# A change to a kernel

A Trainium2 kernel in raw Bass. Each change is traced through the code before it is run; then its result is given, and at the end why.

## The inputs

From the reference program:

~~~python
kernel_name = 'mk_adaln_d2_jaxref_r8_912b45'
~~~

The reference program's inputs, by name, type and shape:

~~~text
L0_attn_x: float32 [2, 2048, 128]
L0_attn_Wq: float32 [128, 128]
L0_attn_Wk: float32 [128, 128]
L0_attn_Wv: float32 [128, 128]
L0_ffn_w_gate: float32 [352, 128]
L0_ffn_w_up: float32 [352, 128]
L0_ffn_w_down: float32 [128, 352]
L0_c: float32 [2, 128]
L0_wmod: float32 [128, 768]
L1_attn_qk: float32 [128, 128]
L1_attn_ov: float32 [128, 128]
L1_ffn_gate_w: float32 [8, 128]
L1_ffn_lb_bias: float32 [8]
L1_ffn_expert_gate_w: float32 [8, 64, 128]
L1_ffn_expert_up_w: float32 [8, 64, 128]
L1_ffn_expert_down_w: float32 [8, 128, 64]
L1_ffn_shared_gate_w: float32 [128, 128]
L1_ffn_shared_up_w: float32 [128, 128]
L1_ffn_shared_down_w: float32 [128, 128]
L1_c: float32 [2, 128]
L1_wmod: float32 [128, 768]
~~~

## The kernel

This version passes the check below. Parts that the changes do not touch are left out, as marked.

~~~python
from contextlib import ExitStack
import concourse.bass as bass
import numpy as np
from concourse import mybir
P = 128
BATCH, SEQ, D = 2, 2048, 128
TILES = SEQ // P
GROUP = 4
GROUPS = TILES // GROUP
BANK = 512
INNER = 352
BLOCK = 16
EXPERTS, EI, SI = 8, 64, 128
# ... lines 14 to 16 left out
K_SIZE = [min(P, INNER - k * P) for k in range(K_TILES)]
LN_EPS = 1e-5
BIG = 1e30
ROUND = 1.5 * 2.0 ** 22
TIES_DOWN = 1.0 - 2.0 ** -22
EXPONENT = 0x7F800000
ODD = V_W = P + 1
ALU = mybir.AluOpType
ACT = mybir.ActivationFunctionType
AX = mybir.AxisListType
F32, BF16, I32 = mybir.dt.float32, mybir.dt.bfloat16, mybir.dt.int32
F32R = mybir.dt.float32r
def score_chunks(layer, i):
    w = (i + 1) * P
    chunks = [(c, min(BANK, w - c)) for c in range(0, w, BANK)]
# ... lines 32 to 40 stand in the diff
    total, out = 0, {}
    for layer in range(2):
        for i in range(TILES):
            out[layer, i] = total
            total += lists(layer, i)
    return out, total
SCORES_BEFORE, SCORES = before(lambda l, i: len(score_chunks(l, i)))
TURNS_BEFORE, TURNS = before(lambda l, i: len(turn_chunks(l, i)))
SLOTS = 2 * TILES
FFN_LAG, DOWN_LAG = 6, 8
WAITS_AT_HEAD = {FFN_LAG: 11, TILES + 1: 8, TILES + 5: 10}
def group_at(slot, first):
    g, off = divmod(slot - first, GROUP)
    return g if off == 0 and 0 <= g < GROUPS else None
def early_group(slot, first):
# ... lines 56 to 64 left out
NEXT_SLOT = SLOTS - GROUP
# ... lines 66 to 74 left out
def turn_order(batch):
    order = []
    for s in range(SLOTS):
        order += input_turns(batch, s)
        for c in range(len(turn_chunks(*divmod(s, TILES)))):
            order.append(("probs", s, c))
# ... lines 81 to 86 left out
for _s in range(SLOTS + 2):
# ... lines 88 to 92 left out
ROPE_SUMS = 2 * (GROUPS - 1)
NORM_GROUPS = (2 * GROUPS, 2 * GROUPS, GROUPS)
parts_before, MAX_PARTS = before(lambda l, i: len(score_chunks(l, i)) if len(score_chunks(l, i)) > 1 else 0)
def build(nc, x, cos, sin, wq, wk, wv, w_gate, w_up, w_down, c0, wmod0, qk, ov, gate_w, lb_bias,
          e_gate, e_up, e_down, s_gate, s_up, s_down, c1, wmod1, out):
    ctx = ExitStack()
    with ctx:
        def sb(name, shape, dt=F32):
            return ctx.enter_context(nc.sbuf_tensor(name, shape, dt))
        def sem(name):
            return ctx.enter_context(nc.semaphore(name))
        x_sb = sb("x_sb", [P, BATCH * TILES, P])
        rope_cos = sb("rope_cos", [P, SEQ])
        rope_sin = sb("rope_sin", [P, SEQ])
        RAW = ["c", "wq", "wk", "wv", "gate_w"]
# ... lines 108 to 113 stand in the diff
        fp4_s = sb("fp4_s", [P, 3, FP4_BLOCKS])
        ov_raw = sb("ov_raw", [P, P])
        wqT, wqrT, wkT, wkrT = (sb(n, [P, P]) for n in ("wqT", "wqrT", "wkT", "wkrT"))
        wv_g = sb("wv_g", [P, BATCH, P])
        qk_sb = sb("qk_sb", [P, P])
        ov_g = sb("ov_g", [P, BATCH, P])
        w_guT = sb("w_guT", [P, 2 * INNER])
        w_dg = sb("w_dg", [P, BATCH, K_TILES, P])
        router_T = sb("router_T", [P, EXPERTS])
        lb_row = sb("lb_row", [P, EXPERTS])
        silu_c = sb("silu_c", [P, 2 * BATCH])
        mod_row = sb("mod_row", [P, BATCH, 2, P])
        ga1_row = sb("ga1_row", [P, BATCH, P])
        COLUMNS = ((0, 0), (0, 1), (1, 0), (1, 1), (1, 3), (1, 4), (1, 5), (0, 2), (0, 5))
        GB1, GA0, GB0 = 6, 7, 8
        mod_col = sb("mod_col", [P, BATCH, len(COLUMNS)])
        ident = sb("ident", [P, P])
        ident_b = sb("ident_b", [P, P], BF16)
        ones = sb("ones", [P, P])
        mask0 = sb("mask0", [P, P + 2], BF16)
        mask1 = sb("mask1", [P, P], BF16)
# ... lines 135 to 154 left out
        rope_t = sb("rope_t", [P, 4, BANK])
        v_sb = sb("v_sb", [P, TILES, V_W])
        probs = sb("probs", [P, 2, SEQ])
        probsT = sb("probsT", [P, 4, BANK])
        fp4_q = probs[:, 0, 0:FP4_W]
        fp4_d = probs[:, 1, 0:BATCH * INNER].rearrange("p (b n) -> p b n", b=BATCH)
        silu_cb = probsT[:, 0, :].rearrange("p (n d) -> p n d", d=P)
        wmod_sb = hT_all[:, 2 * FP4_W:2 * FP4_W + 12 * P].rearrange("p (l n) -> p l n", l=2)
        up_t, low_t = hT[:, 2 * BANK:3 * BANK], hT[:, 3 * BANK:4 * BANK]
# ... lines 164 to 167 left out
        qa = sb("qa", [P, BANK])
        qp = sb("qp", [P, BANK])
        ha = sb("ha", [P, INNER])
        hp = sb("hp", [P, INNER])
        qs = sb("qs", [P, 3, BANK // BLOCK])
# ... lines 173 to 184 left out
        unselT = v_sb[:].rearrange("p t n -> p (t n)")[:, 0:SEQ].bitcast(BF16)
# ... lines 186 to 189 left out
        moe_s, moe_y = (probs[:, 0, n * 2 * BANK:(n + 1) * 2 * BANK].rearrange("p (k n) -> p k n", n=BANK)
                        for n in range(2))
        moe_h = probs[:, 1, :].rearrange("p (k n) -> p k n", n=BANK)
        moe_h_parts = [t[:].rearrange("p (k n) -> p k n", n=BANK) for t in k_parts]
        moe_in = q_parts[0][:].rearrange("p (k part n) -> p k part n", part=2, n=BANK)
        moe_w = [t[:, 0:3 * UNITS * P] for t in h_parts]
        DOWN_AT = 2 * UNITS * P
        ps = ctx.enter_context(nc.psum_tensor("ps", [P, 8 * BANK], F32))
        def bank(n, a=0, b=BANK, rows=P):
            return ps[0:rows, n * BANK + a:n * BANK + b]
        TURN, OUT_AT, GATE, UP = 4, 5, 6, 7
        DOWN = slice(2 * P, 3 * P)
        SUMS = bank(7, 3 * P, 3 * P + 2 * EXPERTS)
        x_loaded = sem("x_loaded")
        c_loaded = sem("c_loaded")
        attn_w_loaded = sem("attn_w_loaded")
        layer1_w_loaded = sem("layer1_w_loaded")
        rope_loaded = sem("rope_loaded")
# ... lines 208 to 213 stand in the diff
        zeroed = sem("zeroed")
        setup_act = sem("setup_act")
        setup_dve = sem("setup_dve")
        fp4_scaled = sem("fp4_scaled")
        fp4_rounded = sem("fp4_rounded")
        fp4_gated = sem("fp4_gated")
        setup_pe = sem("setup_pe")
        dve_step = sem("dve_step")
        xn_ready = sem("xn_ready")
        xn0_ready = sem("xn0_ready")
        proj_ready = sem("proj_ready")
        v_proj_ready = sem("v_proj_ready")
        roped = sem("roped")
        q_ready = sem("q_ready")
        q_high = sem("q_high")
# ... lines 229 to 231 left out
        v_ready = sem("v_ready")
# ... lines 233 to 248 left out
        x_attn = sem("x_attn")
# ... lines 250 to 293 left out
        def _(sp):
            for l, c in enumerate((c0, c1)):
                sp.dma_start(raw[2 * l:2 * l + 2, RAW_AT["c"], :], c).then_inc(c_loaded, 16)
            for l, w in enumerate((wmod0, wmod1)):
                sp.dma_start(wmod_sb[:, l, :], w).then_inc(c_loaded, 16)
            for name, w in (("wq", wq), ("wk", wk), ("wv", wv)):
                sp.dma_start(raw[:, RAW_AT[name], :], w).then_inc(attn_w_loaded, 16)
            sp.dma_start(raw[0:EXPERTS, RAW_AT["gate_w"], :], gate_w).then_inc(attn_w_loaded, 16)
            def load_x(b, t, n, loaded):
                sp.dma_start(x_sb[:, b * TILES + t:b * TILES + t + n, :], x_view[:, b, t:t + n]).then_inc(loaded, 16)
            def load_rope(a, z, loaded):
                sp.dma_start(rope_cos[:, a:z], cos[:, a:z]).then_inc(loaded, 16)
                sp.dma_start(rope_sin[:, a:z], sin[:, a:z]).then_inc(loaded, 16)
            load_x(0, 0, TILES // 2, x_first_loaded)
            whole = INNER // P
            for name, w in (("g", w_gate), ("u", w_up)):
                at = fp4_at[name]
                sp.dma_start(fp4_raw[:, at:at + whole * P].rearrange("p (k h) -> p k h", h=P),
                             w[0:whole * P, :].rearrange("(k p) h -> p k h", p=P)).then_inc(fp4_w_loaded, 16)
                sp.dma_start(fp4_raw[0:INNER - whole * P, at + whole * P:at + (whole + 1) * P],
                             w[whole * P:, :]).then_inc(fp4_w_loaded, 16)
            sp.dma_start(fp4_raw[:, fp4_at["d"]:], w_down).then_inc(fp4_w_loaded, 16)
            load_rope(0, BANK, rope_first_loaded)
            load_x(0, TILES // 2, TILES // 2, x_loaded)
            sp.dma_start(qk_sb[:], qk).then_inc(layer1_w_loaded, 16)
            sp.dma_start(ov_raw[:], ov).then_inc(layer1_w_loaded, 16)
# ... lines 320 to 325 stand in the diff
                if n < 2:
                    sp.dma_start(moe_raw[:, at + 1:at + UNITS, :],
                                 pairs.rearrange("(q a) i h -> (a i) q h", a=2)).then_inc(moe_w_loaded, 16)
                else:
                    sp.dma_start(moe_raw[:, at + 1:at + UNITS, :].rearrange("h q (a i) -> h (q a) i", a=2),
                                 pairs.rearrange("e h i -> h e i")).then_inc(moe_w_loaded, 16)
            for b in range(BATCH):
                for g in range(GROUPS):
                    sp.wait_ge(out_ready, b * GROUPS + g + 1)
                    sp.dma_start(out_view[:, bass.ds(b * TILES + g * GROUP, GROUP), :],
                                 x_sb[:, bass.ds(b * TILES + g * GROUP, GROUP), :]).then_inc(out_stored, 16)
            sp.wait_ge(out_stored, 16 * BATCH * GROUPS)
        @block.gpsimd
        def _(pool):
            pool.memset(ident[:], 0.0).then_inc(zeroed, 1)
            for name in ("g", "u"):
                at = fp4_at[name] + (K_TILES - 1) * P
                pool.wait_ge(zeroed, 1 + (name == "u"))
                pool.memset(fp4_raw[K_SIZE[-1]:P, at:at + P], 0.0).then_inc(zeroed, 1)
            pool.wait_ge(zeroed, 3)
            pool.memset(mask0[:], 0.0).then_inc(zeroed, 1)
            pool.memset(mask1[:], 0.0).then_inc(zeroed, 1)
            pool.memset(half[:], -0.5).then_inc(zeroed, 1)
            pool.memset(ones[:], 1.0).then_inc(zeroed, 1)
            pool.memset(v_sb[:, :, P:V_W], 1.0).then_inc(zeroed, 1)
            pool.memset(unpick[:], 0.0).then_inc(zeroed, 1)
            pool.iota(priority[:], pattern=[[-1, EXPERTS]], base=EXPERTS, channel_multiplier=0,
                      allow_small_or_imprecise_dtypes=True).then_inc(zeroed, 1)
            pool.wait_ge(zeroed, 10)
            pool.affine_select(out=ident[:], in_=ident[:], compare_op=ALU.not_equal, fill=1.0, base=0,
                               pattern=[[-1, P]], channel_multiplier=1).then_inc(consts, 1)
            pool.affine_select(out=mask0[:], in_=mask0[:], compare_op=ALU.is_ge, fill=-BIG, base=1,
                               pattern=[[-1, P + 2]], channel_multiplier=1).then_inc(consts, 1)
            pool.affine_select(out=mask1[:], in_=mask1[:], compare_op=ALU.is_ge, fill=-BIG, base=0,
                               pattern=[[-1, P]], channel_multiplier=1).then_inc(consts, 1)
            uv = unpick[:].rearrange("p q (a i) -> p q a i", a=2)
            pool.affine_select(out=uv, in_=uv, compare_op=ALU.not_equal, fill=-BIG, base=0,
                               pattern=[[-2, PAIRS], [-1, 2], [0, EI]], channel_multiplier=1).then_inc(consts, 1)
            pool.wait_ge(consts, 4)
            pool.tensor_copy(ident_b[:], ident[:]).then_inc(consts, 1)
            def first_rsqrt(n):
                pool.wait_ge(var_ready[1], n)
                pool.tensor_tensor(rstd[:, 2, :], veps[:, 2, :], half[:, 0, :], ALU.pow).then_inc(rstd_ready[1], 1)
            def scale_and_shift(kinds, n):
                rows = slice(0, kinds)
                pool.wait_ge(var_ready[0], n)
                if n > 1:
                    pool.wait_ge(shift_ready, n - 1)
                pool.tensor_scalar(minus_mean[:, rows, :], mv[:, rows, :, 0], -1.0, None, ALU.mult)
                pool.tensor_tensor(rstd[:, rows, :], veps[:, rows, :], half[:, rows, :], ALU.pow).then_inc(rstd_ready[0], 1)
                pool.wait_ge(rstd_ready[0], n)
                pool.tensor_tensor(shift[:, rows, :], minus_mean[:, rows, :], rstd[:, rows, :],
# ... lines 378 to 383 stand in the diff
            pool.tensor_tensor(fp4_q, fp4_q, fp4_abs, ALU.subtract).then_inc(fp4_rounded, 1)
            pool.wait_ge(fp4_rounded, 2)
            pool.tensor_tensor(blocks(fp4_q), blocks(fp4_q), fp4_wide(1), ALU.mult).then_inc(fp4_rounded, 1)
            for b in range(BATCH):
                def modulate_1(g):
                    h = xn[:, g, :].rearrange("p (t d) -> p t d", d=P)
                    row = lambda k: mod_row_now[:, k, :].unsqueeze(1).to_broadcast([P, GROUP, P])
                    pool.wait_ge(xn1_ready, b * GROUPS + g + 1)
                    pool.tensor_tensor(h, h, row(1), ALU.mult).then_inc(h_step, 1)
                    pool.wait_ge(h_step, b * 2 * GROUPS + 2 * g + 1)
                    pool.tensor_tensor(h, h, row(0), ALU.add).then_inc(h_step, 1)
                def hq_scaled(n):
                    pool.wait_ge(hq_grid, b * TILES + n + 1)
                    if n >= 2:
                        pool.wait_ge(turned, TURN_AT[b, "hq", n - 2] + 1)
                    pool.tensor_tensor(hq[:, n % 2, :], ha[:], hp[:], ALU.add).then_inc(hq_step, 1)
# ... lines 400 to 403 left out
                    pool.tensor_tensor(blocks, blocks, qh[:, 2, :].unsqueeze(2).to_broadcast(
                        [P, INNER // BLOCK, BLOCK]), ALU.mult).then_inc(hq_ready, 1)
                def xq_scaled(g):
# ... lines 407 to 409 left out
                    pool.tensor_tensor(xq[:], qa[:], qp[:], ALU.add).then_inc(xq_step, 1)
# ... lines 411 to 414 left out
                    pool.tensor_tensor(blocks, blocks, qs[:, 2, :].unsqueeze(2).to_broadcast(
                        [P, GROUP * P // BLOCK, BLOCK]), ALU.mult).then_inc(xq_ready, 1)
                def rope_sum(g, which):
                    total = rope_t[:, 2 * which, :]
                    pool.wait_ge(roped, b * 4 * GROUPS + 4 * g + 2 * which + 2)
                    pool.tensor_tensor(total, total, rope_t[:, 2 * which + 1, :], ALU.add).then_inc(rope_summed, 1)
                def rope_low(g, which):
                    high, low = (t[:, g * BANK:(g + 1) * BANK] for t in (k_parts, q_parts)[which])
                    pool.wait_ge(rope_high, b * ROPE_SUMS + 2 * (g - 1) + which + 1)
                    pool.tensor_tensor(low, rope_t[:, 2 * which, :], high.bitcast(F32), ALU.subtract).then_inc(q_ready, 1)
                def keys_low(g):
                    cols = slice(g * BANK, (g + 1) * BANK)
# ... lines 427 to 429 left out
                for s in range(SLOTS):
# ... lines 431 to 456 left out
        def _(pe):
# ... lines 458 to 462 left out
            for n, (l, chunk) in enumerate(COLUMNS):
                mm = pe.matmul(bank(3, 2 * n, 2 * n + 2), wmod_sb[:, l, chunk * P:(chunk + 1) * P],
                               silu_c[:, 2 * l:2 * l + 2], start=True, stop=True)
            mm.then_inc(setup_pe, 1)
# ... lines 467 to 469 left out
            for b in range(BATCH):
                mm = pe.matmul(bank(2, b * P, (b + 1) * P), silu_cb[:, 2 + b, :], wmod_sb[:, 1, 2 * P:3 * P],
                               start=True, stop=True)
            mm.then_inc(setup_pe, 1)
            def turn_normed(g):
                for t in range(GROUP):
                    mm = pe.transpose(bank(TURN, t * P, (t + 1) * P), xn[:, g, t * P:(t + 1) * P], ident[:])
                mm.then_inc(turned, 1)
            def keep_clock(free_bank, times):
                for _ in range(times):
                    pe.matmul(bank(free_bank), ident_b[:], unpick[:].rearrange("p q n -> p (q n)"), start=True, stop=True)
            def project_0(g, which):
                for dst, w in zip((GATE, UP), ((wkT, wkrT), (wqT, wqrT))[which]):
                    pe.matmul(bank(dst), w[:], hT[:, g * BANK:(g + 1) * BANK], start=True, stop=True).then_inc(proj_ready, 1)
            pe.wait_ge(attn_w_loaded, 16 * 4)
            for n, group in enumerate(SETUP_T):
# ... lines 486 to 503 left out
                for k, src in enumerate(group):
                    mm = pe.transpose(bank(TURN + n % GROUP, k * P, k * P + src.shape[0], src.shape[1]), src,
                                      ident[0:src.shape[0], 0:src.shape[0]])
                mm.then_inc(setup_pe, 1)
            pe.wait_ge(setup_act, 1 + len(SETUP_T))
            def score_products(s, c):
                layer, i = divmod(s, TILES)
                keys = (k_parts, h_parts)[layer]
                start, width = score_chunks(layer, i)[c]
                last = c == len(score_chunks(layer, i)) - 1
                full = width // P * P
                tile = slice(i * P, (i + 1) * P)
                def products(cols, stop):
                    passes = ((0, 0), (0, 1), (1, 0))
                    for n, (q, k) in enumerate(passes):
# ... lines 519 to 532 stand in the diff
                    mm = pe.matmul(bank(UP, t * P, (t + 1) * P), hT[:, (g * GROUP + t) * P:(g * GROUP + t + 1) * P],
                                   weights[:, bass.ds(batch, 1), :].rearrange("p a n -> p (a n)"),
                                   start=True, stop=True)
                mm.then_inc(v_proj_ready, 1)
            def first_values_and_scores(b, batch):
                pe.wait_ge(roped, (b + 1) * 4 * GROUPS + 4)
                project_v_of(batch, 0, wv_g)
                pe.wait_ge(q_ready, (b + 1) * Q_READY + 2)
                score_products(0, 0)
            pe.wait_ge(setup_dve, 3)
            first_values_and_scores(-1, 0)
            for b in range(BATCH):
                def bank_free(key):
                    pe.wait_ge(copied, TURN_AT[b, *key])
                def out_of_bank(key):
                    pe.wait_ge(copied, TURN_AT[b, *key] + 1)
                def turn_group(key):
                    kind, g = key
                    if kind == "fp4_in":
                        pe.wait_ge(xq_ready, b * GROUPS + g + 1)
                        bank_free(key)
                        for t in range(GROUP):
                            mm = pe.transpose(bank(TURN, t * P, (t + 1) * P), xq[:, t * P:(t + 1) * P], ident[:])
                        mm.then_inc(turned, 1)
# ... lines 557 to 565 left out
                def project_0_in(s):
# ... lines 567 to 572 left out
                    if k is not None:
                        out_of_bank(("norm0", k))
                        pe.wait_ge(v_ready, b * 2 * GROUPS + k)
# ... lines 576 to 588 left out
                def scores(s, c):
                    layer, i = divmod(s, TILES)
                    done = min(c, len(score_chunks(*divmod(s - 1, TILES))) - 1)
                    pe.wait_ge(exp_done, b * SCORES + SCORES_BEFORE[divmod(s - 1, TILES)] + done + 1)
                    if i % GROUP == 0 and c == 0:
                        pe.wait_ge(q_ready, b * Q_READY + (2 * GROUPS + i // GROUP + 1 if layer else 2 * (i // GROUP) + 2))
                        if layer:
                            pe.wait_ge(keys_ready, b * GROUPS + i // GROUP + 1)
                    if layer == 0 and i % GROUP == GROUP - 1 and i + 1 < TILES and c == 0:
                        pe.wait_ge(q_ready, b * Q_READY + 2 * (i // GROUP) + 3)
                    score_products(s, c)
                def turn_probs(s, c):
                    layer, i = divmod(s, TILES)
                    first, chunk = c * BANK, turn_chunks(layer, i)[c]
                    last = first + sum(size for _, size in chunk)
                    need = max(k for k, (at, w) in enumerate(score_chunks(layer, i)) if at < last)
                    pe.wait_ge(exp_done, b * SCORES + SCORES_BEFORE[layer, i] + need + 1)
                    bank_free(("probs", s, c))
                    for k, (j, size) in enumerate(chunk):
                        mm = pe.transpose(bank(TURN, k * P, (k + 1) * P, size),
                                          probs[:, s % 2, j * P:j * P + size], ident[:])
                    mm.then_inc(turned, 1)
                def outputs_read(s):
                    if s >= 1:
                        pe.wait_ge(x_attn, b * SLOTS + s)
                    if s > DOWN_LAG:
                        pe.wait_ge(x_ffn, b * TILES + min(s - DOWN_LAG, TILES))
                def values(s, c):
                    layer, i = divmod(s, TILES)
                    out_of_bank(("probs", s, c))
                    chunks = turn_chunks(layer, i)
                    if c == 0:
                        outputs_read(s)
                        pe.wait_ge(v_ready, b * 2 * GROUPS + (GROUPS + i // GROUP if layer else
                                                              min((i + 1) // GROUP, GROUPS - 1)) + 1)
                    for k, (j, size) in enumerate(chunks[c]):
                        n = TURNS_BEFORE[layer, i] + c
                        mm = pe.matmul(bank(OUT_AT, 0, V_W), probsT[0:size, n % 4, k * P:(k + 1) * P],
                                       v_sb[0:size, j, :], start=(c == 0 and k == 0),
                                       stop=(c == len(chunks) - 1 and k == len(chunks[c]) - 1))
                    mm.then_inc(pv_done, 1)
                def gate_up(n):
# ... lines 631 to 635 left out
                    if v1_group(n + FFN_LAG) is not None:
                        pe.wait_ge(v_ready, b * 2 * GROUPS + GROUPS + v1_group(n + FFN_LAG) + 1)
# ... lines 638 to 642 left out
                    if early_group(s, V0_SLOT) is not None:
                        pe.wait_ge(v_ready, b * 2 * GROUPS + early_group(s, V0_SLOT) + 1)
# ... lines 645 to 650 left out
                def turn_hq(n):
                    pe.wait_ge(hq_ready, b * TILES + n + 1)
                    bank_free(("hq", n))
                    for k, size in enumerate(K_SIZE):
                        mm = pe.transpose(bank(TURN, k * P, (k + 1) * P, size),
                                          hq[:, n % 2, k * P:k * P + size], ident[:])
                    mm.then_inc(turned, 1)
                def down(n):
                    out_of_bank(("hq", n))
                    outputs_read(n + DOWN_LAG)
                    for k, size in enumerate(K_SIZE):
                        mm = pe.matmul(bank(OUT_AT, DOWN.start, DOWN.stop), hqT[0:size, k * P:(k + 1) * P],
                                       w_dg[0:size, bass.ds(b, 1), k, :].rearrange("p a n -> p (a n)"),
                                       start=(k == 0), stop=(k == K_TILES - 1))
                    mm.then_inc(down_ready, 1)
                def project_1(s):
# ... lines 667 to 670 left out
                    if g is not None:
                        pe.matmul(bank(GATE), qk_sb[:], hT[:, g * BANK:(g + 1) * BANK],
# ... lines 673 to 677 left out
                def logits(g):
# ... lines 679 to 683 left out
                    if g < 3:
                        pe.wait_ge(v_ready, b * 2 * GROUPS + GROUPS + min(g + 3, GROUPS))
                    for t in range(GROUP):
                        mm = pe.matmul(bank(UP, t * EXPERTS, (t + 1) * EXPERTS), hT_group[:, t * P:(t + 1) * P],
                                       router_T[:], start=True, stop=True)
                    mm.then_inc(logits_ready, 1)
                for s in range(SLOTS):
                    following = len(score_chunks(*divmod(s + 1, TILES))) if s + 1 < SLOTS else 0
# ... lines 692 to 721 left out
                if b + 1 < BATCH:
                    pe.wait_ge(v_ready, (b + 1) * 2 * GROUPS + 1)
# ... lines 724 to 727 left out
            for n in range(3 * UNITS):
                mm = pe.transpose(bank(4 + n // GROUP, n % GROUP * P, (n % GROUP + 1) * P), moe_raw[:, n, :], ident[:])
            mm.then_inc(moe_w_turned, 1)
            keep_clock(3, 17)
            pe.wait_ge(unsel_ready, 1)
            for t in range(BATCH * TILES):
                half_bank = bank(t // 8, (t % 8) * EI, (t % 8 + 1) * EI).bitcast(BF16)
                mm = pe.transpose(half_bank, unsel[:, t, :], ident_b[:])
                if t % TILES == TILES - 1:
                    mm.then_inc(unsel_turned, 1)
# ... lines 738 to 740 left out
            for b in range(BATCH):
                def moe_gate_up(n):
# ... lines 743 to 751 left out
                    if u:
                        pe.matmul(bank(pair), unpick[:, u - 1, :], unselT[:, bass.ds(b * SEQ + g * BANK, BANK)],
# ... lines 754 to 768 left out
                def turn_y(g):
# ... lines 770 to 772 left out
                    for t in range(GROUP):
                        mm = pe.transpose(bank(TURN + g % 2, t * P, (t + 1) * P), moe_y[:, g % 2, t * P:(t + 1) * P],
                                          ident[:])
                    mm.then_inc(moe_turned, 1)
# ... lines 777 to 789 left out
        def _(act):
# ... lines 791 to 803 left out
            act.activation(wv_g[:].rearrange("p b n -> p (b n)"), turned_group(1)[:, 0:BATCH * P],
                           ACT.Copy).then_inc(setup_act, 1)
            act.wait_ge(turned, 1)
            act.activation(hT[:, 0:BANK], bank(TURN), ACT.Identity, scale=mod_col[:, 0, 1:2],
                           bias=mod_col[:, 0, 0:1]).then_inc(copied, 1)
            act.wait_ge(fp4_rounded, 3)
            for b in range(BATCH):
                act.activation(fp4_d[:, b, :], fp4_q[:, fp4_at["d"]:], ACT.Copy,
                               scale=mod_col[:, b, GB0:GB0 + 1]).then_inc(fp4_gated, 1)
            for n in range(2):
                act.activation(w_guT[:, n * INNER:(n + 1) * INNER], turned_group(2 + n)[:, 0:INNER],
                               ACT.Copy).then_inc(setup_act, 1)
            for b in range(BATCH):
                src = turned_group(4 + b).rearrange("p (k n) -> p k n", n=P)
                act.activation(w_dg[:, b, 0:K_TILES - 1, :], src[:, 0:K_TILES - 1, :], ACT.Copy)
# ... lines 819 to 824 stand in the diff
            def first_exp(b):
                start, width = score_chunks(0, 0)[0]
                act.wait_ge(max_ready, (b + 1) * SLOTS + 1)
                act.activation(probs[:, 0, start:start + width], ps[:, start:start + width], ACT.Exp,
                               bias=neg_max[:, 0:1]).then_inc(exp_done, 1)
            put_v_at(0, 0)
            first_exp(-1)
            for b in range(BATCH):
                def filled(key):
                    act.wait_ge(turned, TURN_AT[b, *key] + 1)
                def copy_group(key):
                    kind, g = key
                    filled(key)
                    if kind == "fp4_in":
                        act.activation(xqT[:], bank(TURN), ACT.Copy).then_inc(copied, 1)
# ... lines 840 to 843 left out
                    cols = slice(g * BANK, (g + 1) * BANK)
# ... lines 845 to 866 left out
                def put_projected(s):
# ... lines 868 to 870 left out
                    if g is not None:
                        act.wait_ge(proj_ready, b * 5 * GROUPS + 4 * GROUPS + g + 1)
                        act.activation(q_parts[0][:, g * BANK:(g + 1) * BANK], bank(GATE), ACT.Copy,
# ... lines 874 to 876 left out
                def exp(s, c):
                    start, width = score_chunks(*divmod(s, TILES))[c]
                    if c == 0:
                        act.wait_ge(max_ready, b * SLOTS + s + 1)
                        if s >= 2:
                            last = len(turn_chunks(*divmod(s - 2, TILES))) - 1
                            act.wait_ge(turned, TURN_AT[b, "probs", s - 2, last] + 1)
                    width = min(width, SEQ - start)
                    act.activation(probs[:, s % 2, start:start + width], ps[:, start:start + width], ACT.Exp,
# ... lines 886 to 896 left out
                def copy_probs(s, c):
                    layer, i = divmod(s, TILES)
                    n = TURNS_BEFORE[layer, i] + c
                    filled(("probs", s, c))
                    if n >= 4:
                        act.wait_ge(pv_done, b * TURNS + n - 3)
                    chunk = turn_chunks(layer, i)[c]
                    full = sum(P for _, size in chunk if size == P)
                    ins = None
                    if full:
                        ins = act.activation(probsT[:, n % 4, 0:full], bank(TURN, 0, full), ACT.Copy)
                    if chunk[-1][1] == 1:
                        ins = act.activation(probsT[0:1, n % 4, full:full + P], bank(TURN, full, full + P, 1),
                                             ACT.Copy)
                    ins.then_inc(copied, 1)
                def round_rope(g, which):
                    act.wait_ge(rope_summed, b * ROPE_SUMS + 2 * (g - 1) + which + 1)
                    act.activation((k_parts, q_parts)[which][0][:, g * BANK:(g + 1) * BANK], rope_t[:, 2 * which, :],
# ... lines 915 to 919 left out
                for s in range(SLOTS):
# ... lines 921 to 955 left out
            act.activation(moe_w[0][:, 0:DOWN_AT + P], ps[:, 4 * BANK:4 * BANK + DOWN_AT + P],
                           ACT.Copy).then_inc(moe_w_ready, 1)
            for n in range(BATCH):
                act.wait_ge(unsel_turned, n + 1)
                act.activation(unselT[:, n * SEQ:(n + 1) * SEQ], ps[:, n * SEQ // 2:(n + 1) * SEQ // 2].bitcast(BF16),
# ... lines 961 to 989 left out
        def _(dve):
            steps = [0]
            def link(ins):
                steps[0] += 1
                ins.then_inc(dve_step, 1)
                dve.wait_ge(dve_step, steps[0])
            dve.wait_ge(setup_act, 1)
            dve.wait_ge(zeroed, 10)
            for n in range(2 * BATCH):
                last = dve.tensor_scalar(silu_cb[:, n, :], ones[:], silu_c[:, n:n + 1], None, ALU.mult)
            last.then_inc(setup_dve, 1)
            def at_least_quarter(dst, src, shape):
# ... lines 1002 to 1005 left out
                link(dve.scalar_tensor_tensor(out=up, in0=src, scalar=0.0, in1=up, op0=ALU.is_ge, op1=ALU.mult))
                link(dve.scalar_tensor_tensor(out=low, in0=src, scalar=0.0, in1=low, op0=ALU.is_lt, op1=ALU.mult))
                link(dve.tensor_tensor(dst, up, low, ALU.add))
            def send_statistics(kind, kinds, link):
# ... lines 1010 to 1013 left out
                rows = slice(kind, kind + kinds)
                dve.tensor_scalar(veps[:, rows, :], mv[:, rows, :, 1], LN_EPS, None, ALU.add).then_inc(var_ready[kind // 2], 1)
# ... lines 1016 to 1022 left out
            def first_normalise(b, batch, g):
                dve.wait_ge(rstd_ready[1], (b + 1) * GROUPS + g + 1)
                for t in range(GROUP):
                    ins = dve.tensor_scalar(xn[:, g, t * P:(t + 1) * P], first_tile(batch, g * GROUP + t), mv[:, 2, t, 0:1],
                                            rstd[:, 2, t:t + 1], ALU.subtract, ALU.mult)
                ins.then_inc(xn0_ready, 1)
            def first_rotate(b, which, link):
                high, low = (t[:, 0:BANK] for t in (k_parts, q_parts)[which])
                total = rope_t[:, 2 * which, :]
                for n in range(2):
                    dve.wait_ge(proj_ready, (b + 1) * 5 * GROUPS + 2 * which + n + 1)
                    dve.tensor_tensor(rope_t[:, 2 * which + n, :], bank((GATE, UP)[n]),
                                      (rope_cos, rope_sin)[n][:, 0:BANK], ALU.mult).then_inc(roped, 1)
                dve.wait_ge(roped, (b + 1) * 4 * GROUPS + 2 * which + 2)
                link(dve.tensor_tensor(total, total, rope_t[:, 2 * which + 1, :], ALU.add))
# ... lines 1038 to 1044 left out
            for n in (1, 3, 5):
                link(dve.tensor_scalar(mod_col[:, :, n:n + 1], cols[:, :, n:n + 1], 1.0, None, ALU.add))
            at_least_quarter(mod_col[:, :, GB1:GB0 + 1], cols[:, :, GB1:GB0 + 1], "p (b n) -> p b n")
            dve.wait_ge(attn_w_loaded, 16 * 4)
            for b in range(BATCH):
                last = dve.tensor_scalar(wv_s[:, b, :], raw[:, RAW_AT["wv"], :], mod_col[:, b, GA0:GA0 + 1], None,
                                         ALU.mult)
            last.then_inc(setup_dve, 1)
# ... lines 1053 to 1057 left out
            link(dve.tensor_scalar(fp4_s[:, 1, :], fp4_s[:, 0, :], 1.0 / 6.0, 1e-12, ALU.mult, ALU.max))
            link(dve.reciprocal(fp4_s[:, 2, :], fp4_s[:, 1, :]))
            link(dve.scalar_tensor_tensor(out=blocks(fp4_q), in0=blocks(fp4_raw), scalar=TIES_DOWN, in1=fp4_wide(2),
                                          op0=ALU.mult, op1=ALU.mult))
            link(dve.tensor_scalar(fp4_abs.bitcast(I32), fp4_q.bitcast(I32), EXPONENT, None, ALU.bitwise_and))
            dve.tensor_scalar(fp4_abs, fp4_abs, 1.0, ROUND, ALU.max, ALU.mult).then_inc(fp4_scaled, 1)
# ... lines 1064 to 1068 left out
            rows = ps[:, 0:BATCH * BANK].rearrange("p (b n) -> p b n", b=BATCH)
            dve.tensor_copy(mod_row[:, :, 0, :], rows[:, :, 0:P])
            dve.tensor_scalar(mod_row[:, :, 1, :], rows[:, :, P:2 * P], 1.0, None, ALU.add)
# ... lines 1072 to 1075 left out
            link(dve.tensor_tensor(ov_g[:], ov_raw[:].unsqueeze(1).to_broadcast([P, BATCH, P]), ga1_row[:], ALU.mult))
            dve.wait_ge(rope_loaded, 32)
            dve.wait_ge(x_loaded, 32)
            def first_maximum(b):
                start, width = score_chunks(0, 0)[0]
                dve.wait_ge(scores_ready, (b + 1) * SCORES + 1)
                dve.tensor_reduce(neg_max[:, 0:1], ps[:, start:start + width], AX.X, ALU.max,
                                  negate=True).then_inc(max_ready, 1)
            first_maximum(-1)
            for b in range(BATCH):
# ... lines 1086 to 1089 left out
                def normalise(kind, n, g):
                    dve.wait_ge(rstd_ready[kind // 2], b * NORM_GROUPS[kind] + n + 1)
                    for t in range(GROUP):
                        ins = dve.tensor_scalar(xn[:, g, t * P:(t + 1) * P], x_tile(g * GROUP + t), mv[:, kind, t, 0:1],
                                                rstd[:, kind, t:t + 1], ALU.subtract, ALU.mult)
# ... lines 1095 to 1102 left out
                def rotate(g, which, banks):
                    cols = slice(g * BANK, (g + 1) * BANK)
                    if g >= 1:
                        dve.wait_ge(q_ready, b * Q_READY + 2 * g - 1 + which)
                    for n in range(2):
                        dve.wait_ge(proj_ready, b * 5 * GROUPS + 4 * g + 2 * which + n + 1)
                        dve.tensor_tensor(rope_t[:, 2 * which + n, :], bank(banks[n]),
                                          (rope_cos, rope_sin)[n][:, cols], ALU.mult).then_inc(roped, 1)
# ... lines 1111 to 1115 left out
                def maximum(s, c):
                    chunks = score_chunks(*divmod(s, TILES))
                    start, width = chunks[c]
                    dve.wait_ge(scores_ready, b * SCORES + SCORES_BEFORE[divmod(s, TILES)] + c + 1)
                    single = len(chunks) == 1
                    if c == 0 and s >= 2:
                        dve.wait_ge(exp_done, b * SCORES + SCORES_BEFORE[divmod(s - 1, TILES)])
                    dst = neg_max[:, s % 2:s % 2 + 1] if single else row_max[:, s % 2, c:c + 1]
                    ins = dve.tensor_reduce(dst, ps[:, start:start + width], AX.X, ALU.max, negate=single)
                    if single:
                        ins.then_inc(max_ready, 1)
                    else:
                        ins.then_inc(max_part, 1)
                        if c == len(chunks) - 1:
                            dve.wait_ge(max_part, b * MAX_PARTS + parts_before[divmod(s, TILES)] + len(chunks))
                            dve.tensor_reduce(neg_max[:, s % 2:s % 2 + 1], row_max[:, s % 2, 0:len(chunks)], AX.X,
                                              ALU.max, negate=True).then_inc(max_ready, 1)
                def finish(s):
# ... lines 1134 to 1139 stand in the diff
                    if ffn_tile(s, DOWN_LAG) is not None:
                        add_down(s - DOWN_LAG)
                    dve.wait_ge(x_attn, b * SLOTS + s + 1)
                    ins = statistics(0, i)
                    if ffn_tile(s, DOWN_LAG) is not None:
                        ins = statistics(1, s - DOWN_LAG)
                    if s % GROUP == GROUP - 1:
                        link(ins)
                        send_statistics(0, 1 + (ffn_tile(s, DOWN_LAG) is not None), link)
                def quantise(a, m, src, n_blocks, scales, last_wait):
                    by_block = lambda t: t.rearrange("p (k e) -> p k e", e=BLOCK)
                    link(dve.tensor_reduce(scales[:, 0, :], by_block(src), AX.X, ALU.max,
                                           apply_absolute_value=True))
                    last_wait()
                    link(dve.tensor_scalar(scales[:, 2, :], scales[:, 0, :], 1.0 / 6.0, 1e-12, ALU.mult, ALU.max))
                    link(dve.reciprocal(scales[:, 1, :], scales[:, 2, :]))
                    link(dve.scalar_tensor_tensor(
                        out=by_block(a), in0=by_block(src), scalar=TIES_DOWN,
                        in1=scales[:, 1, :].unsqueeze(2).to_broadcast([P, n_blocks, BLOCK]), op0=ALU.mult, op1=ALU.mult))
                    link(dve.tensor_scalar(m.bitcast(I32), a.bitcast(I32), EXPONENT, None,
                                           ALU.bitwise_and))
                    last = dve.tensor_scalar(m, m, 1.0, ROUND, ALU.max, ALU.mult)
                    return last
# ... lines 1163 to 1168 left out
                def combine(n):
                    dve.wait_ge(tanh_ready, b * TILES + n + 1)
                    link(dve.scalar_tensor_tensor(out=silu_g[:, n % 2, :], in0=silu_g[:, n % 2, :], scalar=1.0,
                                                  in1=bank(GATE, 0, INNER), op0=ALU.add, op1=ALU.mult))
                    dve.scalar_tensor_tensor(out=silu_g[:, n % 2, :], in0=silu_g[:, n % 2, :], scalar=0.5,
                                             in1=bank(UP, 0, INNER), op0=ALU.mult, op1=ALU.mult).then_inc(gu_used, 1)
# ... lines 1175 to 1180 left out
                def add_down(n):
                    dve.wait_ge(down_ready, b * TILES + n + 1)
                    dve.tensor_tensor(x_tile(n), x_tile(n), bank(OUT_AT, DOWN.start, DOWN.stop),
                                      ALU.add).then_inc(x_ffn, 1)
                    dve.wait_ge(x_ffn, b * TILES + n + 1)
                def take_logits(g):
                    dve.wait_ge(copied, TURN_AT[b, "norm3", g] + 1)
                    dve.tensor_copy(hT_all[:, bass.ds(b * SEQ + g * BANK, BANK)], hT_group[:])
                    dve.wait_ge(logits_ready, b * GROUPS + g + 1)
                    dve.tensor_tensor(logits_sb[:, bass.ds(b * TILES + g * GROUP, GROUP), :], bank(UP, 0, GROUP * EXPERTS).rearrange(
                        "p (t e) -> p t e", e=EXPERTS), lb_row[:].unsqueeze(1).to_broadcast([P, GROUP, EXPERTS]),
                                      ALU.add).then_inc(logits_sum, 1)
                def q_low(g):
                    cols = slice(g * BANK, (g + 1) * BANK)
                    dve.wait_ge(q_high, b * GROUPS + g + 1)
                    dve.scalar_tensor_tensor(out=q_parts[1][:, cols], in0=bank(GATE), scalar=float(D) ** -0.5,
                                             in1=q_parts[0][:, cols].bitcast(F32), op0=ALU.mult,
                                             op1=ALU.subtract).then_inc(q_ready, 1)
                link(dve.tensor_copy(mod_row_now[:], mod_row[:, bass.ds(b, 1), :, :].rearrange("p a k n -> p (a k) n")))
                for s in range(SLOTS):
                    following = len(score_chunks(*divmod(s + 1, TILES))) if s + 1 < SLOTS else 0
# ... lines 1202 to 1229 left out
                normalise_in_slot(SLOTS + 1)
# ... lines 1231 to 1239 left out
            def pick(chosen, values, top, which):
                link(dve.tensor_reduce(top, values, AX.X, ALU.max))
                link(dve.tensor_tensor(key, values, over_experts(top), ALU.is_ge))
                link(dve.tensor_tensor(key, key, over_tiles(priority[:]), ALU.mult))
                link(dve.tensor_reduce(which, key, AX.X, ALU.max))
                link(dve.tensor_tensor(chosen, key, over_experts(which), ALU.is_equal))
            def split_input(b, g):
                start = b * SEQ + g * BANK if g < GROUPS else b * -SEQ + (BATCH - 1) * SEQ + (g - GROUPS) * BANK
                src = hT_all[:, bass.ds(start, BANK)]
# ... lines 1249 to 1256 left out
            link(dve.scalar_tensor_tensor(out=rest, in0=first, scalar=-4.0, in1=scores, op0=ALU.mult, op1=ALU.add))
            pick(second, rest, top2, pick2)
            link(dve.tensor_tensor(key, first, second, ALU.add))
            dve.wait_ge(unsel_zeroed, 1)
            dve.tensor_scalar(unsel[:, :, 0:EXPERTS], key, -1.0, 1.0, ALU.mult, ALU.add).then_inc(unsel_ready, 1)
            dve.wait_ge(moe_w_ready, 1)
            dve.tensor_tensor(moe_w[1][:, 0:DOWN_AT + P], ps[:, 4 * BANK:4 * BANK + DOWN_AT + P],
                              moe_w[0][:, 0:DOWN_AT + P].bitcast(F32), ALU.subtract).then_inc(moe_w_ready, 1)
            link(dve.tensor_tensor(total, top1, top2, ALU.add))
            link(dve.tensor_scalar(total, total, 1e-8, None, ALU.add))
            link(dve.reciprocal(inv, total))
            link(dve.tensor_tensor(w1, top1, inv, ALU.mult))
            link(dve.tensor_tensor(w2, top2, inv, ALU.mult))
            link(dve.tensor_tensor(weight, first, over_experts(w1), ALU.mult))
            link(dve.tensor_tensor(rest, second, over_experts(w2), ALU.mult))
            link(dve.tensor_tensor(weight, weight, rest, ALU.add))
            dve.tensor_reduce(totals[:, 0:EXPERTS], weight.rearrange("p t e -> p e t"), AX.X, ALU.add)
            dve.tensor_reduce(totals[:, EXPERTS:2 * EXPERTS], key.rearrange("p t e -> p e t"), AX.X,
                              ALU.add).then_inc(totals_ready, 1)
# ... lines 1276 to 1280 left out
            link(dve.tensor_tensor(mean_w[:, 0, :], mean_w[:, 0, :], mean_w[:, 3, :], ALU.mult))
            by_half = mean_w[:, 0, :].rearrange("p (q a) -> p q a", a=2)
            for a in range(2):
                rows = slice(a * EI, (a + 1) * EI)
                link(dve.tensor_copy(mean_c[rows, :], by_half[rows, :, a]))
            down = slice(DOWN_AT + P, 3 * UNITS * P)
            scaled = moe_y[:, 0, :]
            link(dve.tensor_tensor(scaled.rearrange("p (q n) -> p q n", n=P),
                                   ps[:, 4 * BANK + DOWN_AT + P:4 * BANK + 3 * UNITS * P].rearrange(
                                       "p (q n) -> p q n", n=P), mean_c[:].unsqueeze(2).to_broadcast([P, PAIRS, P]),
                                   ALU.mult))
# ... lines 1292 to 1295 left out
            for b in range(BATCH):
# ... lines 1297 to 1302 left out
                def add_y(g):
                    dve.wait_ge(moe_turned, b * GROUPS + g + 1)
                    tiles = x_sb[:, bass.ds(b * TILES + g * GROUP, GROUP), :].rearrange("p t d -> p (t d)")
                    dve.tensor_tensor(tiles, tiles, bank(TURN + g % 2), ALU.add).then_inc(out_ready, 1)
                for n in range(N):
# ... lines 1308 to 1310 left out
                    dve.tensor_tensor(moe_h[:, n % MOE_DEPTH, :], moe_s[:, n % 2, :], bank(2 * (n % 2) + 1),
                                      ALU.mult).then_inc(moe_product, 1)
# ... lines 1313 to 1349 left out
~~~

## The check

Each version is built for the chip and then run in the instruction-level simulator with its race detector on. The run must end, and the outputs must be finite and agree with the reference within bounds. A version can fail by a data race, a semaphore race, a deadlock, NaN or inf, wrong values, a read of memory that it has not written, or a refusal by the build. The simulator fills memory that was never written with NaN and refuses most reads of bytes that still belong to an earlier tile. The race detector takes semaphore waits and drains, with what follows from them, as order. Queue order serves between TensorE's matmuls and transposes, except in the row-tile case below; on another engine it does not order a compute instruction's write after an earlier compute instruction's read, whatever the distance. It also counts as data races, when nothing orders them, two engines on one PSUM bank and 32-partition quadrant, reads included; two matmuls from different row tiles of one tiling mode into one bank and quadrant; and two Pool instructions in which different Q7 cores both read or both write the same 16 partitions, the cores being counted from each operand's start partition. A wait on an engine's compute instruction covers its earlier compute instructions. Most reads of SBUF or PSUM bytes last written under another tensor's name are refused, padding included.

## Change 1, to the kernel above

~~~diff
--- before.py
+++ after.py
@@ -32,9 +32,12 @@
     if layer == 0 and i < TILES - 1:
         chunks[-1] = (chunks[-1][0], chunks[-1][1] + 1)
     return chunks
+EDGE_FROM = 9
+def edge_by_vector(layer, i):
+    return layer == 0 and EDGE_FROM <= i < TILES - 1
 def turn_chunks(layer, i):
     tiles = [(j, P) for j in range(i + 1)]
-    if layer == 0 and i < TILES - 1:
+    if layer == 0 and i < EDGE_FROM:
         tiles.append((i + 1, 1))
     return [tiles[c:c + GROUP] for c in range(0, len(tiles), GROUP)]
 def before(lists):
@@ -108,6 +111,10 @@
         raw = sb("raw", [P, len(RAW), P])
         RAW_AT = {name: n for n, name in enumerate(RAW)}
         moe_raw = sb("moe_raw", [P, 3 * UNITS, P])
+        EDGE_TILE = EDGE_FROM // GROUP * GROUP
+        EDGE = slice(P - 32, P)
+        v_edge = moe_raw[:].rearrange("p n d -> p (n d)")[:, 0:(TILES - EDGE_TILE) * V_W].rearrange(
+            "p (t n) -> p t n", n=V_W)
         wv_s = sb("wv_s", [P, BATCH, P])
         FP4_W = 2 * K_TILES * P + INNER
         FP4_BLOCKS = FP4_W // BLOCK
@@ -208,6 +215,8 @@
         x_first_loaded = sem("x_first_loaded")
         rope_first_loaded = sem("rope_first_loaded")
         fp4_w_loaded = sem("fp4_w_loaded")
+        edge_zeroed = sem("edge_zeroed")
+        v_edge_loaded = sem("v_edge_loaded")
         moe_w_loaded = sem("moe_w_loaded")
         out_stored = sem("out_stored")
         consts = sem("consts")
@@ -320,6 +329,20 @@
             sp.dma_start(lb_row[:], lb_bias.partition_broadcast(P)).then_inc(layer1_w_loaded, 16)
             load_rope(BANK, SEQ, rope_loaded)
             load_x(1, 0, TILES, x_loaded)
+            sp.wait_ge(edge_zeroed, 1)
+            for b in range(BATCH):
+                for g in range(EDGE_TILE // GROUP, GROUPS):
+                    sp.wait_ge(v_ready, b * 2 * GROUPS + g + 1)
+                    if b and g == EDGE_TILE // GROUP:
+                        sp.wait_ge(x_attn, (b - 1) * SLOTS + TILES)
+                    done = b * (GROUPS - EDGE_TILE // GROUP) + g - EDGE_TILE // GROUP
+                    if done:
+                        sp.wait_ge(v_edge_loaded, 16 * done)
+                    tiles = slice(g * GROUP - EDGE_TILE, (g + 1) * GROUP - EDGE_TILE)
+                    sp.dma_start(v_edge[P - 1:P, tiles, :], v_sb[0:1, g * GROUP:(g + 1) * GROUP, :]).then_inc(v_edge_loaded, 16)
+            EDGES = BATCH * (GROUPS - EDGE_TILE // GROUP)
+            sp.wait_ge(v_edge_loaded, 16 * EDGES)
+            sp.wait_ge(x_attn, (BATCH - 1) * SLOTS + TILES)
             for n, (shared, pairs) in enumerate(((s_gate, e_gate), (s_up, e_up), (s_down, e_down))):
                 at = n * UNITS
                 sp.dma_start(moe_raw[:, at, :], shared).then_inc(moe_w_loaded, 16)
@@ -378,6 +401,7 @@
                                    ALU.mult).then_inc(shift_ready, 1)
             first_rsqrt(1)
             first_rsqrt(2)
+            pool.memset(v_edge[:], 0.0).then_inc(edge_zeroed, 1)
             pool.wait_ge(fp4_scaled, 1)
             pool.tensor_tensor(fp4_q, fp4_q, fp4_abs, ALU.add).then_inc(fp4_rounded, 1)
             pool.wait_ge(fp4_rounded, 1)
@@ -519,14 +543,16 @@
                         mm = pe.matmul(ps[:, cols], q_parts[q][:, tile], keys[k][:, cols],
                                        start=(n == 0), stop=(stop and n == len(passes) - 1))
                     return mm
-                mm = products(slice(start, start + full), not last)
+                beyond = 2 if width > full else 0
+                within = beyond if full < BANK and edge_by_vector(layer, i) else 0
+                mm = products(slice(start, start + full + within), not last)
                 if last:
-                    mm = pe.matmul(ps[:, start + full - P:start + full], ident_b[:],
-                                   (mask0, mask1)[layer][:, 0:P], start=False, stop=True)
-                    if width > full:
-                        beyond = slice(start + full, start + full + 2)
-                        products(beyond, False)
-                        mm = pe.matmul(ps[:, beyond], ident_b[:], mask0[:, P:P + 2], start=False, stop=True)
+                    mm = pe.matmul(ps[:, start + full - P:start + full + within], ident_b[:],
+                                   (mask0, mask1)[layer][:, 0:P + within], start=False, stop=True)
+                    if beyond > within:
+                        alone = slice(start + full, start + full + 2)
+                        products(alone, False)
+                        mm = pe.matmul(ps[:, alone], ident_b[:], mask0[:, P:P + 2], start=False, stop=True)
                 mm.then_inc(scores_ready, 1)
             def project_v_of(batch, g, weights):
                 for t in range(GROUP):
@@ -819,6 +845,8 @@
                 act.activation(w_dg[0:K_SIZE[-1], b, K_TILES - 1, :], src[0:K_SIZE[-1], K_TILES - 1, :],
                                ACT.Copy).then_inc(setup_act, 1)
             def put_v_at(g, n):
+                if n % (2 * GROUPS) >= GROUPS:
+                    act.wait_ge(v_edge_loaded, 16 * (GROUPS - EDGE_TILE // GROUP) * (n // (2 * GROUPS) + 1))
                 act.wait_ge(v_proj_ready, n + 1)
                 act.activation(v_sb[:, g * GROUP:(g + 1) * GROUP, 0:P],
                                bank(UP).rearrange("p (t d) -> p t d", d=P), ACT.Copy).then_inc(v_ready, 1)
@@ -1134,6 +1162,13 @@
                     layer, i = divmod(s, TILES)
                     dve.wait_ge(pv_done, b * TURNS + TURNS_BEFORE[layer, i] + len(turn_chunks(layer, i)))
                     acc = bank(OUT_AT, 0, V_W)
+                    if edge_by_vector(layer, i):
+                        per_batch = GROUPS - EDGE_TILE // GROUP
+                        dve.wait_ge(v_edge_loaded, 16 * (b * per_batch + (i + 1) // GROUP - EDGE_TILE // GROUP + 1))
+                        edge = acc[EDGE, :]
+                        link(dve.scalar_tensor_tensor(out=edge, in0=v_edge[EDGE, i + 1 - EDGE_TILE, :],
+                                                      scalar=probs[EDGE, s % 2, (i + 1) * P:(i + 1) * P + 1],
+                                                      in1=edge, op0=ALU.mult, op1=ALU.add))
                     link(dve.reciprocal(rsum[:, s % 2:s % 2 + 1], acc[:, P:V_W]))
                     dve.scalar_tensor_tensor(out=x_tile(i), in0=acc[:, 0:P], scalar=rsum[:, s % 2:s % 2 + 1],
                                              in1=x_tile(i), op0=ALU.mult, op1=ALU.add).then_inc(x_attn, 1)
~~~

### Trace

1. Hunks in order.
- `turn_chunks`: the extra one-row tile is kept only for layer 0, i < 9. `edge_by_vector` covers i = 9..14.
- `EDGE_TILE` = 8 and `EDGE` = 96:128. `v_edge` is a view of `moe_raw`, 8 × 129 floats.
- Semaphores `edge_zeroed` and `v_edge_loaded` are new.
- SP: four copies of `v_sb` row 0 into `v_edge` row 127, then two waits, placed ahead of the MoE weight loads.
- Pool: zeroes `v_edge`.
- PE: for edge tiles, the two extra score columns join the main products and the mask matmul when `full < BANK`.
- ACT: layer 1 V copies wait on `v_edge_loaded`.
- DVE: `finish` adds probability × v into `acc` rows 96..127 (bank 5).

2. Turn lists. i = 9: 10 tiles, 3 chunks, as before. i = 10: 3 chunks. i = 11: 12 tiles, 3 chunks, formerly 4. i = 12..14: 4 chunks. `TURNS_BEFORE` and `TURNS` are derived from the same function, and so are `turn_order`, `values` and `pv_done`. In slot 11 the following scores have 4 chunks against 3 turns. Could a slot loop mishandle that? Slot 19 already has one turn chunk (4 tiles) with two following score chunks, so unequal counts occur in the passing version. The slot bodies are left out.

3. Does `turn_probs` still cover the last score chunk? i = 9: last = 1280, and the chunk at 1024 is below it. i = 11: last = 1536, and the final chunk is (1024, 513), included. i = 12: last = 1664, and chunk (1536, 129) is included. So the final `pv_done` of a slot follows every exp of that slot, through `turned` and `copied`.

4. Score matmuls. i = 9: start 1024, full 256, `within` 2, columns 1024..1281, even width 258. i = 12: 1536..1665. i = 14: full 384, up to 1921, inside bank 3. Keys in the extra columns belong to the same group, since full < 512 means tile i+1 is in that group. i = 11: full = 512, `within` = 0, so `beyond > within` takes the old branch in the next bank. The mask becomes `mask0[:, 0:130]`, whose columns P and P+1 are what the old separate matmul used. The mask matmul has start=False on columns whose bits the first product has set, so it accumulates. i < 9 and layer 1 reduce to the former code.

5. Arithmetic. `mask0` keeps j ≤ p + 1, so column P of the mask is open only for p = 127. Rows 96..126 get exp of about -1e30, which is 0, multiplied by zeros in `v_edge`. Row 127 gets probability × row 0 of tile i+1. The copy includes column 128, the 1.0 for the sum. The exp width reaches column (i+1)·128: for i = 9, 1024 + 257 ends at 1280 inclusive. The result equals the removed rank-one matmul term.

6. Who writes `v_edge` before it is read? `pool.memset(v_edge[:], 0.0)` covers all 128 partitions, under the name `moe_raw`. SP waits `edge_zeroed` 1 before its DMA. The view takes 1032 of the 3·UNITS·128 floats. With `unpick` matched to one matmul bank, PAIRS is 4, and one shared unit plus pairs gives 5 units and 1920 floats, so it fits.

7. Source of the copies. SP waits `v_ready` 3, then 4, then 11, then 12. These are ACT's writes of groups 2 and 3 in each batch. The ones column came from Pool's earlier memset, and Pool's `edge_zeroed` covers its earlier instructions. The copy shape is [1, 4, 129] on both sides, with no cast.

8. `v_edge_loaded` counts. The first copy has done = 0; the next ones wait 16, 32 and 48. Only one transfer is in flight, so partial increments from two DMAs cannot fill one wait; the Trainium skill's DMA page requires the full 16 for landed data. DVE at b = 0: i = 9, 10 wait 16; i = 11 (12//4 = 3) waits 32, as do i = 12..14. At b = 1: 48, then 64.

9. Can layer 1 V overwrite `v_sb` while SP reads it? `put_v_at` with n = 4..7 waits 32, and n = 12..15 waits 64. That is after both copies of the batch. n = 8..11 follow on the same ACT queue behind the wait for 32. Later `unselT` writes over `v_sb` come after the wait for 64.

10. Reuse of `v_edge`. Before batch 1's first copy SP waits `x_attn` 16, which finish(15) of batch 0 gives. Every edge read is linked before its slot's `x_attn` increment. Before the MoE loads SP waits 64 and `x_attn` 48 = 32 + 16. So neither a DMA nor a DVE access is left open under them.

11. Deadlock? finish(11) needs copy 2, which needs `v_ready` 4; values(11) had already required min(12//4, 3) + 1 = 4. finish(9) needs `v_ready` 3, required by values(9). ACT's wait for 32 depends on earlier ACT work, on SP and, through `edge_zeroed`, on Pool's memset. Batch 1's copies need `x_attn` 16, long reached. The MoE loads now start in batch 1's layer 1, while their printed consumer is the transpose after both batches. Output DMAs follow. No cycle shows.

12. The DVE operation. `out` and `in1` are the same fp32 PSUM range, `in0` is SBUF and `scalar` is a [32, 1] SBUF pointer. One tensor input comes from PSUM, and the SBUF operands both start at partition 96. The in-place range has identical patterns. `link` completes it before `reciprocal` reads column 128.

13. Bank 5. `finish` waits the slot's full `pv_done` before touching `acc`. PE's next `values` or `down` waits `x_attn` through `outputs_read`. The new access sits between those, in the window where `reciprocal` already read the bank. Does slot 11's lost chunk move `down(3)` after the last values? Slots 16..19 have one turn chunk and slots 8..10 three, each with a `down`, so its placement served those counts. The PE order itself is left out.

14. The new read of `probs[96:128, s % 2, (i+1)·128]` by DVE. The next writer is exp(s+2), which waits for the turns of s, not for `x_attn`. Those turns do not order DVE's read. The other wait is `max_ready` for s + 2. It is produced by DVE, and the linked edge operation is complete by then if finish(s) stands before the last maximum of s + 2. In the printed part, `following` shows maxima for s + 1 sitting in slot s. values(s+1) needs `x_attn` s + 1, so finish(s) must be issued early, and finish(s) in slot s fits `outputs_read` and `add_down(s - DOWN_LAG)`. Then maximum(s+2) in slot s + 1 follows it. The DVE slot body is left out, so this remains the least certain order. For s = 14 the writer exp(16) touches only columns 0..127.

15. Forecast. No printed line gives a fault. The riskiest new access is DVE's read of `probs` against exp(s+2), closed by `act.wait_ge(max_ready, b * SLOTS + s + 1)` together with DVE's order. The `v_edge` reuse is closed by the `x_attn` and `v_edge_loaded` waits on SP. A pass is expected; the remaining risk is a data race if finish(s) is deferred in the lines left out.

Verdict before the run: it passes the check (chance of passing: 83 in 100).

### Result

The version passed the check. It also gave the right result on a Trainium2 chip.

## Why change 1 passed

A near version failed with a data race:

~~~text
RaceCondition: Serialization hazard (Pool instruction with Q7 core 6 writing SBUF partitions 96-111 then Pool instruction with Q7 core 0 writing SBUF partitions 96-111): the earlier instruction is Pool instruction #11 and engine Pool is only synchronized with Pool instructions through #7 when the current instruction issues; two Q7 cores both reading, or both writing, the same 16 SBUF partitions at the same time can corrupt data and hang the Pool engine (seen on trn2 hardware). Make the Pool engine wait for the earlier instruction's completion before it issues the current one.
Earlier instruction:
[cut]
~~~

From that version to this one:

~~~diff
--- before.py
+++ after.py
@@ -336,4 +336,7 @@
                     if b and g == EDGE_TILE // GROUP:
                         sp.wait_ge(x_attn, (b - 1) * SLOTS + TILES)
+                    done = b * (GROUPS - EDGE_TILE // GROUP) + g - EDGE_TILE // GROUP
+                    if done:
+                        sp.wait_ge(v_edge_loaded, 16 * done)
                     tiles = slice(g * GROUP - EDGE_TILE, (g + 1) * GROUP - EDGE_TILE)
                     sp.dma_start(v_edge[P - 1:P, tiles, :], v_sb[0:1, g * GROUP:(g + 1) * GROUP, :]).then_inc(v_edge_loaded, 16)
@@ -368,5 +371,4 @@
             pool.memset(half[:], -0.5).then_inc(zeroed, 1)
             pool.memset(ones[:], 1.0).then_inc(zeroed, 1)
-            pool.memset(v_edge[EDGE, :, :], 0.0).then_inc(edge_zeroed, 1)
             pool.memset(v_sb[:, :, P:V_W], 1.0).then_inc(zeroed, 1)
             pool.memset(unpick[:], 0.0).then_inc(zeroed, 1)
@@ -400,4 +402,5 @@
             first_rsqrt(1)
             first_rsqrt(2)
+            pool.memset(v_edge[:], 0.0).then_inc(edge_zeroed, 1)
             pool.wait_ge(fp4_scaled, 1)
             pool.tensor_tensor(fp4_q, fp4_q, fp4_abs, ALU.add).then_inc(fp4_rounded, 1)
~~~

The place where it could most easily have broken is Pool's clearing of `v_edge`. The message supplies the deciding rule: two Q7 cores must not both write the same 16 partitions unless Pool waits for the earlier instruction. In a Pool compute instruction the cores are counted from the operand's start partition.

The near version issued `pool.memset(v_edge[EDGE, :, :], 0.0)`, with `EDGE` = 96:128, straight after `pool.memset(ones[:], 1.0)`. No wait stood between them. A full-height memset gives partitions 96-111 to core 6, while an operand starting at 96 gives them to core 0, exactly the message's two cores. The message does not name the tensors. The later one is likely the `v_edge` memset and the earlier one likely that of `ones`.

The passing version writes `pool.memset(v_edge[:], 0.0)` after `first_rsqrt(2)`. It starts at partition 0, like the neighbouring `rstd` and `fp4_q` operations, so each core keeps its own 16 partitions. Which of the two, the start or the place, would suffice alone was not run; by the rule the start at 0 does.

The memsets of `fp4_raw[K_SIZE[-1]:P, ...]` also start at 96. They are protected by `pool.wait_ge(zeroed, 1 + (name == "u"))` before each and `pool.wait_ge(zeroed, 3)` after.

The trace in hindsight. The forecast was right, but the trace never examined the Q7 cores. Step 6 noted that the memset "covers all 128 partitions" only to settle that the bytes were written before being read, not which core writes them.

The recounts hold: `v_ready` 3, 4, 11, 12; `v_edge_loaded` 16, 32, 48, 64; `x_attn` 16 and 48; 8 × 129 = 1032.

Step 6's UNITS and PAIRS, and the slot orders in steps 2, 13 and 14, rested on left-out lines. The pass settles for the simulator the doubt over the `probs` read against exp(s+2), and the uneven turn and score counts in slot 11. The separate run on a chip gave the right result.

To carry over. When a Pool memset or other compute instruction is added, compare its operand's start partition with its unwaited Pool neighbours. A start at 96 beside starts at 0 puts different Q7 cores on the same 16 partitions.
